# A change to a kernel

A Trainium2 kernel in raw Bass. Each change is traced through the code before it is run; then its result is given, and at the end why.

## The inputs

From the reference program:

~~~python
kernel_name = 'mk_seq_postln_d2_jaxref_r4_633cd6'
~~~

The reference program's inputs, by name, type and shape:

~~~text
L0_attn_x: float32 [4, 1024, 256]
L0_attn_A: float32 [16]
L0_attn_W_b: float32 [16, 256]
L0_attn_b_b: float32 [16]
L0_attn_W_c: float32 [256, 16]
L0_attn_b_c: float32 [256]
L0_attn_D: float32 [256]
L0_attn_W_t: float32 [1, 256]
L0_attn_b_t: float32 [1]
L0_attn_W_o: float32 [256, 256]
L0_attn_b_o: float32 [256]
L0_ffn_Wg: float32 [256, 8]
L0_ffn_W1: float32 [8, 256, 512]
L0_ffn_b1: float32 [8, 512]
L0_ffn_W2: float32 [8, 512, 256]
L0_ffn_b2: float32 [8, 256]
L1_attn_ln_w: float32 [256]
L1_attn_ln_b: float32 [256]
L1_attn_W_qkv: float32 [256, 768]
L1_attn_b_qkv: float32 [768]
L1_attn_W_proj: float32 [256, 256]
L1_attn_b_proj: float32 [256]
L1_ffn_w_gate: float32 [704, 256]
L1_ffn_w_up: float32 [704, 256]
L1_ffn_w_down: float32 [256, 704]
~~~

## The kernel

This version passes the check below. Parts that the changes do not touch are left out, as marked.

~~~python
from contextlib import ExitStack
import numpy as np
import concourse.bass as bass
from concourse import mybir
F32 = mybir.dt.float32
F32R = mybir.dt.float32r
U32 = mybir.dt.uint32
ALU = mybir.AluOpType
ACT = mybir.ActivationFunctionType
AX = mybir.AxisListType
P = 128
B, S, D = 4, 1024, 256
N = 16
TT = S // P
DC = D // P
HALF = 512
NH = S // HALF
E, HID = 8, 512
# ... lines 19 to 23 left out
KT = S // P
STACK = 3 * DH
MROWS = STACK + 2
ROW = 64
LEAD = 12
I = 704
# ... lines 30 to 34 left out
LN_EPS = 1e-5
STEP = float(2 ** 22 + 16)
BIG = 3.0e38
ST = 256
SA = ST // P
TILES = 2 * B * S // ST + E - 1
# ... lines 41 to 44 left out
I32 = mybir.dt.int32
class Flow:
    def __init__(self, sem, per):
        self.sem, self.per, self.seen = sem, per, 0
# ... lines 49 to 56 stand in the diff
    def inc(self, ins, by=1):
        ins.then_inc(self.sem, by)
        self.seen += by
    def wait(self, eng, n):
        eng.wait_ge(self.sem, n)
def transformer(nc, xT, state_cols, WtT, WbT, Wc4, WoT, Dv, bo, sel, Wg, W1, b1, W2, b2, rev,
                lnw_d, lnb_d, Wqkv, bqkv_d, Wproj, bproj, w_gate, w_up, w_down, ident_d, out):
    ctx = ExitStack()
    with ctx:
        def sb(name, shape, dt=F32):
            return ctx.enter_context(nc.sbuf_tensor(name, shape, dt))
        def sem(name):
# ... lines 69 to 85 left out
        X = sb("X", [P, TT, D])
        XT = sb("XT", [P, DC, S])
        st = sb("st", [P, TT, 6])
        mv = sb("mv", [P, TT, 2])
        ve = sb("ve", [P, 2, TT])
        lnv = sb("lnv", [P, 2, TT])
        y0 = sb("y0", [P, 2, TT])
        yt = sb("yt", [P, 2, TT])
        rstd = sb("rstd", [P, 2, TT])
        rt = sb("rt", [P, 6, T2, E])
        r1 = sb("r1", [P, 8, T2])
        rsA = sb("rsA", [P, T2])
# ... lines 98 to 103 stand in the diff
        keep = sb("keep", [P, E * T2])
        count = sb("count", [P, E])
        M2 = sb("M2", [P, E, T2])
        run = sb("run", [P, E * T2])
        rank = sb("rank", [P, E * T2])
        pick = sb("pick", [P, 2, T2, E])
        sv = sb("sv", [P, B, 2, TT])
        svb = sb("svb", [P, 2, TT])
        full = sb("full", [P, E, S * B // ST])
# ... lines 113 to 117 left out
        posb = sb("posb", [P, 2, TT], U32)
# ... lines 119 to 131 left out
        Qs = sb("Qs", [P, NB, S], F32R)
        Ks = sb("Ks", [P, NB, S], F32R)
        Qh = sb("Qh", [P, DC, S], F32R)
        Kh = sb("Kh", [P, DC, S], F32R)
        Ql1 = sb("Ql1", [P, S], F32R)
        Kl1 = sb("Kl1", [P, S], F32R)
        V = sb("V", [P, KT, HEADS, 32])
        Pb = sb("Pb", [P, 2, 4, HALF])
        OT = sb("OT", [P, 4, S])
        MX = sb("MX", [P, 2, 2, TT, 2])
        NM = sb("NM", [P, 2, TT])
        NMs = sb("NMs", [P, 2, 2, TT], F32R)
# ... lines 144 to 150 stand in the diff
        R2 = Vf[:, 0:TT * D].rearrange("p (t d) -> p t d", t=TT)
        Pbf = Pb[:, :, :, :].rearrange("p k g n -> p (k g n)")
        Qhf = Qh[:, :, :].rearrange("p c s -> p (c s)").bitcast(F32)
        Khf = Kh[:, :, :].rearrange("p c s -> p (c s)").bitcast(F32)
        xTb = [v[:, 2 * S * k:2 * S * (k + 1)].rearrange("p (c s) -> p c s", c=DC) for v in (OTf, Pbf) for k in range(2)]
        hh_sb = Kl1[:, :].bitcast(F32)
        aa = Vf[:, 3 * S:4 * S]
        bu = Vf[:, S:2 * S]
        Xa = [X[:, :, :], Qhf.rearrange("p (t d) -> p t d", t=TT)]
        W1t = [Pf[k][:, 0:2 * HID].rearrange("p (c n) -> p c n", c=DC) for k in range(2)]
        W2t = [Pf[k][:, 2 * HID:].rearrange("p (c d) -> p c d", d=D) for k in range(2)]
        Xm = [OTf[:, k * SA * D:(k + 1) * SA * D].rearrange("p (a d) -> p a d", a=SA) for k in range(3)]
        XTm = [OTf[:, (3 + k) * DC * ST:(4 + k) * DC * ST].rearrange("p (c n) -> p c n", c=DC) for k in range(1)]
        HTm = [OTf[:, (2 + k) * HC * ST:(3 + k) * HC * ST].rearrange("p (c n) -> p c n", c=HC) for k in range(2)]
        Ym = [Vf[:, S + k * SA * D:S + (k + 1) * SA * D].rearrange("p (a d) -> p a d", a=SA) for k in range(2)]
        b2t = [Vf[:, 2 * S + k * D:2 * S + (k + 1) * D] for k in range(2)]
        XTm.append(Vf[:, 3 * S:3 * S + DC * ST].rearrange("p (c n) -> p c n", c=DC))
        entry = lambda v, n: v.rearrange("p (n w) -> p n w", n=2 * TT)
        lowhot = [entry(v, P) for v in (OTf[:, 0:2 * S], OTf[:, 2 * S:], Vf[:, 0:2 * S], Vf[:, 2 * S:])]
        highhot = [entry(v[:, 0:2 * TT * COLS], COLS) for v in (
            Khf, XT[:, :, :].rearrange("p c s -> p (c s)"), X[:, :, :].rearrange("p t d -> p (t d)"), Qhf)]
        GT = XT[:, 0, 0:HALF].rearrange("p (c o n) -> p c o n", c=DC, o=DC)
        HmT = XT[:, 1, 0:D].rearrange("p (o n) -> p o n", o=DC)
# ... lines 174 to 183 stand in the diff
        XW = Pf[1][:, TT * D // 2:]
        SGb, Hb, qn_h, qm_h, HQ = (OTf[:, k * I:(k + 1) * I] for k in range(5))
        HT = Pf[1][:, 0:IC * P].rearrange("p (c n) -> p c n", c=IC)
# ... lines 187 to 189 left out
        PS = ctx.enter_context(nc.psum_tensor("PS", [P, 8, HALF], F32))
        def h_dram(name, shape):
            return nc.dram_tensor(name, shape, F32, kind="Internal").ap()
        x_mid = h_dram("x_mid", [B * S, D])
        y_slot = h_dram("y_slot", [TILES * ST, D])
        s_const = sem("s_const")
        s_pro = sem("s_pro")
        s_proA = sem("s_proA")
        s_scan = sem("s_scan")
        s_proT = sem("s_proT")
        s_wq = sem("s_wq")
        s_wld = [sem(f"s_wld{w}") for w in range(3)]
        s_late = sem("s_late")
        s_wqn = sem("s_wqn")
        s_wtr = sem("s_wtr")
        s_wev = sem("s_wev")
        s_one = sem("s_one")
        UN = 2 * TT * 2
# ... lines 208 to 224 stand in the diff
            "tab", "b1", "w1a", "w1b", "w2a", "w2b", "xa", "xb", "xc", "b2a", "b2b", "wgs", "wgc", "gt", "gte", "gw", "hm", "ht", "hte", "hw",
            "tp", "te", "hp", "hr", "yp", "ye", "sta", "stb")}
        spare = {k: sem("s_held_" + k) for k in ("sp", "pool", "act", "dve", "pe")}
        def hold(eng, name):
            eng.sem_inc(spare[name], 1)
# ... lines 230 to 248 left out
        WN = [Khf[0:WP, :].rearrange("p (t k) -> p t k", t=WT),
              XT[:, :, :].rearrange("p c s -> p (c s)")[0:WP, :].rearrange("p (t k) -> p t k", t=WT),
              X[:, :, :].rearrange("p t d -> p (t d)")[:, 0:DC * I].rearrange("p (t k) -> p t k", t=DC)]
        WQ1, WQ2 = Ql1[:, :].bitcast(F32), Kl1[:, :].bitcast(F32)
        turns = []
        for w, wT in enumerate((wgT, wuT)):
# ... lines 255 to 265 left out
        def _(sp):
            def load(dst, src, done=s_const):
                sp.dma_start(dst, src).then_inc(done, 16)
# ... lines 269 to 278 left out
            for b in range(B):
                sp.dma_start(xTb[b], xT.rearrange("(c p) s -> p c s", p=P)[:, :, b * S:(b + 1) * S]).then_inc(s_wq, 16)
# ... lines 281 to 288 left out
            def load_ffn(w, src):
                sp.dma_start(WN[w], src.rearrange("(t p) k -> p t k", p=WP if w < 2 else P)).then_inc(s_wld[w], 16)
            for b in range(B):
                C["xn"].wait(sp, TT * (b + 1))
                C[f"mid{b % 2}"].inc(sp.dma_start(x_mid[b * S:(b + 1) * S, :].rearrange("(t p) d -> p t d", p=P), Xa[b % 2]), by=16)
            C["tab"].wait(sp, 1)
            def load_w1(k):
                e = sp.value_load(tab[0:1, k:k + 1], min_val=0, max_val=E - 1)
                if k >= 2:
                    C["hp"].wait(sp, HC * (k - 1))
                C["w1a" if k % 2 == 0 else "w1b"].inc(sp.dma_start(
                    W1t[k % 2], W1[bass.ds(e, 1), :, :].rearrange("o (c p) n -> p (o c) n", p=P)), by=16)
                return e
            def load_w2(k, e):
                if k >= 2:
                    C["yp"].wait(sp, SA * (k - 1))
                if k == 0:
                    C["ix"].wait(sp, 2)
                C["w2a" if k % 2 == 0 else "w2b"].inc(sp.dma_start(
                    W2t[k % 2], W2[bass.ds(e, 1), :, :].rearrange("o (c p) n -> p (o c) n", p=P)), by=16)
                if k >= 2:
                    C["ye"].wait(sp, k - 1)
                C["b2a" if k % 2 == 0 else "b2b"].inc(sp.dma_start(
                    b2t[k % 2], b2[bass.ds(e, 1), :].to_broadcast([P, D])), by=16)
            def store_y(k):
                C["ye"].wait(sp, k + 1)
                C["sta" if k % 2 == 0 else "stb"].inc(sp.dma_start(
                    y_slot[k * ST:(k + 1) * ST, :].rearrange("(a p) d -> p a d", p=P), Ym[k % 2]), by=16)
            e_now = load_w1(0)
            for k in range(TILES):
# ... lines 319 to 324 left out
                if k in (1, 4, 7):
                    for q in range(2):
                        C[f"mid{q}"].wait(sp, 16 * B // 2)
# ... lines 328 to 330 left out
            sp.wait_ge(s_wev, len(turns))
            sp.wait_ge(s_one, 1)
            for k in range(NB):
                for a in range(2):
                    sp.dma_start(Ks[ROW * a + STACK:ROW * a + MROWS, k, :].bitcast(F32), ones[:, :]).then_inc(s_one, 16)
            with sp.Fori(0, B) as b:
                for p in range(NP):
                    k = p % NB
                    if p == NB:
                        F["qkv"].wait(sp, b, 8)
                    if p >= NB:
                        F["bp"].wait(sp, b, 2 * KT * (p - NB + 1))
                    for dst, high, parts in ((Qs, Qh, (0, 1, 0)), (Ks, Kh, (0, 0, 1))):
                        low = Ql if dst is Qs else Kl
                        if p == 0:
                            F["qkv"].wait(sp, b, 2 if dst is Qs else 4)
                        for a in range(2):
                            h = 2 * p + a
                            c, r = h // CH, (h % CH) * DH
                            hi, lo = high[r:r + DH, c, :].bitcast(F32), low[c][r:r + DH, :].bitcast(F32)
# ... lines 351 to 357 stand in the diff
                                           X[:, :, :]), by=16)
                F["outd"].wait(sp, b, 16)
                sp.sem_inc(F["xfree"].sem, 1)
                F["xfree"].seen += 1
            sp.wait_ge(F["outd"].sem, 16 * B)
        @block.gpsimd
        def _(pool):
# ... lines 365 to 375 left out
            for k in range(TILES):
                if k >= 3:
                    C["tp"].wait(pool, k - 2)
                for a in range(SA):
                    C[("xa", "xb", "xc")[k % 3]].inc(pool.indirect_dma_start(
                        Xm[k % 3][:, a, :], None, x_mid[:, :], bass.IndirectOffsetOnAxis(idx[:, SA * k + a:SA * k + a + 1], 0)), by=16)
# ... lines 382 to 384 left out
            with pool.Fori(0, B) as b:
                F["qsf"].wait(pool, b, 1)
                hold(pool, "pool")
                F["xin"].inc(pool.dma_start(
                    Xin, x_mid.rearrange("(n p) d -> p n d", p=P)[:, bass.ds(b * TT, TT), :]), by=16)
# ... lines 390 to 401 stand in the diff
                    F["sld"].wait(pool, b, turn_slot(p) + 1)
                    if p >= NB:
                        F["bp"].wait(pool, b, 2 * KT * (p - NB + 1))
                    hold(pool, "pool")
                    for a in range(2):
                        for hl in range(2):
                            r, at = ROW * a + STACK + hl, (2 * a + hl) * TT
                            F["mrow"].inc(pool.dma_start(
                                Qs[r:r + 1, p % NB, :].rearrange("o (t q) -> o t q", t=TT).bitcast(F32),
                                MR[at:at + TT, p % 2, :].bitcast(F32)), by=16)
            pool.wait_ge(s_one, 1 + 16 * 2 * NB)
        @block.scalar
        def _(act):
            act.preload_act_table_set("natural_log_exp_and_others")
            act.wait_ge(s_const, N_CONST)
            C["gt"].wait(act, 1)
            C["gte"].inc(act.activation(XT[:, 0, 0:HALF], PS[:, 4, :], ACT.Copy))
            act.wait_ge(s_proT, 1)
            C["hm"].inc(act.activation(Hm, PS[:, 7, 0:D], ACT.Copy))
            act.wait_ge(s_proT, 2)
            act.wait_ge(s_pro, 3)
            act.activation(aa.rearrange('p (h n) -> p h n', h=NH), PS[:, 0:2, :], ACT.Exp, scale=-1.0, bias=cols[:, 6:7]).then_inc(s_proA, 1)
            act.activation(bu.rearrange('p (h n) -> p h n', h=NH), PS[:, 2:4, :], ACT.Identity, bias=cols[:, 2:3]).then_inc(s_proA, 1)
            C["ht"].wait(act, 1)
            C["hte"].inc(act.activation(XT[:, 1, 0:D], PS[:, 6, 0:D], ACT.Copy))
            C["gw"].wait(act, 1)
            C["gw"].inc(act.activation(Gm[:, :, D:DW], PS[:, 5, E:E + DC * E].rearrange("p (c e) -> p c e", c=DC), ACT.Copy))
            C["hw"].wait(act, 1)
            for b in range(B):
                ins = act.activation(Hz[32 * b:32 * b + 32, b, D:DW], PS[32 * b:32 * b + 32, 5, 4 * E:5 * E], ACT.Copy)
            C["hw"].inc(ins)
            act.wait_ge(s_scan, 1)
            act.activation(aa[:, :], aa[:, :], ACT.Exp, scale=cols[:, 0:1]).then_inc(s_proA, 1)
            def normalise(h):
                b, q = h // 2, h // 2 % 2
                C["ve"].wait(act, h + 1)
                C["rs"].inc(act.activation(lnv[:, 0, 0:4], ve[:, 0, 0:4], ACT.Ln))
                C["rs"].wait(act, 2 * h + 1)
                C["rs"].inc(act.activation(y0[:, 0, 0:4], lnv[:, 0, 0:4], ACT.Exp, scale=-0.5))
                C["nm"].wait(act, h + 1)
                if b >= 2 and h % 2 == 0:
                    C[f"mid{q}"].wait(act, 16 * (b // 2))
                for t in range(4):
                    C["xn"].inc(act.activation(Xa[q][:, 4 * (h % 2) + t, :], PS[:, 4 * (h % 2) + t, 0:D], ACT.Identity,
                                               scale=rsA[:, 4 * (h % 4) + t:4 * (h % 4) + t + 1],
                                               bias=nmA[:, 4 * (h % 4) + t:4 * (h % 4) + t + 1]))
            for h in range(2 * B):
                normalise(h)
                if h in (4, 7):
                    C["df"].wait(act, 1 + h // 7)
                    C["ee"].inc(act.activation(r1[:, 5, :], r1[:, 4, :], ACT.Exp))
            act.wait_ge(s_late, N_LATE)
            def x_turned(k):
# ... lines 455 to 457 left out
                C["te"].inc(act.activation(XTm[k % 2], PS[:, 0, :].rearrange("p (c n) -> p c n", c=DC), ACT.Copy))
            x_turned(0)
            C["b1"].wait(act, 1)
            for k in range(TILES):
                if k >= 2:
                    C["yp"].wait(act, SA * (k - 1))
                for hc in range(HC):
                    C["hp"].wait(act, HC * k + hc // 2 * 2 + 2)
                    C["hr"].inc(act.activation(HTm[k % 2][:, hc, :], PS[:, 2 + 2 * (k % 2) + hc // 2, hc % 2 * ST:(hc % 2 + 1) * ST],
                                               ACT.Relu, bias=b1t[:, k, hc:hc + 1]))
                if k + 1 < TILES:
                    x_turned(k + 1)
                if k in w_tile:
                    n = w_tile.index(k)
# ... lines 472 to 490 stand in the diff
                        F["trp"].wait(act, b, base + u + 1)
                        dst = XT[:, c, th * HALF:(th + 1) * HALF]
                        if scale is None:
                            ins = act.activation(dst, PS[:, u, :], ACT.Copy)
                        else:
# ... lines 496 to 504 stand in the diff
                    c, w, th = u // 4, (u % 4) // 2, u % 2
# ... lines 506 to 519 stand in the diff
                            n = 2 * (KT * p + kt) + qh
                            F["bp"].wait(act, b, n + 1)
                            if n >= 4:
                                F["pv"].wait(act, b, (n - 4) // 2 + 1)
                            F["ex"].inc(act.activation(Pb[:, kt % 2, 2 * qh:2 * qh + 2, :],
                                                       PS[:, 2 * qh:2 * qh + 2, :], ACT.Exp, scale=0.25))
                        if kt == 0 and p > 0:
                            evac_o(p - 1)
                evac_o(NP - 1)
                for n in range(TT):
                    t = tile_of(n)
                    F["mp"].wait(act, b, n + 1)
                    for c in range(DC):
# ... lines 533 to 541 stand in the diff
                        F["xt"].inc(act.activation(XT[:, c, th * HALF:(th + 1) * HALF], PS[:, 4 * th + c, :], ACT.Copy))
                turned_half(0)
                act.preload_act_table_set("silu_and_others")
                def silu(t):
                    F["gup"].wait(act, b, t + 1)
                    if t:
                        F["hh"].wait(act, b, t)
                    F["sg"].inc(act.activation(SGb.rearrange("p (a n) -> p a n", a=2), PS[:, 0:2, 0:IH], ACT.Silu))
                silu(0)
                turned_half(1)
# ... lines 552 to 567 stand in the diff
            for b in range(B):
                for c in range(DC):
                    pe.matmul(PS[32 * b:32 * b + 32, 7, 0:D], wc_sb[:, c, :], wo_sb[:, c, :], start=(c == 0), stop=False)
                ins = pe.matmul(PS[32 * b:32 * b + 32, 7, 0:D], sel_sb[:, :], bo_sb[:, :], start=False, stop=True)
# ... lines 572 to 581 left out
            for m, w in enumerate((wt_sb, wb_sb)):
# ... lines 583 to 606 left out
            def state_out(h):
# ... lines 608 to 610 left out
                for q in range(4):
                    if h >= 2:
                        C["xn"].wait(pe, 4 * (h - 2) + q + 1)
# ... lines 614 to 621 left out
            def ranks(g):
                h = 4 + 2 * g
                C["mk"].wait(pe, g + 1)
                C["xn"].wait(pe, 4 * h + 2)
# ... lines 626 to 644 left out
            def x_turn(k):
                pe.wait_ge(C[("xa", "xb", "xc")[k % 3]].sem, 16 * SA * (k // 3 + 1))
# ... lines 647 to 652 left out
            def first_layer(k):
                C["te"].wait(pe, k + 1)
                pe.wait_ge(C["w1a" if k % 2 == 0 else "w1b"].sem, 16 * (k // 2 + 1))
# ... lines 656 to 663 left out
            def second_layer(k):
                C["hr"].wait(pe, HC * (k + 1))
                pe.wait_ge(C["w2a" if k % 2 == 0 else "w2b"].sem, 16 * (k // 2 + 1))
# ... lines 667 to 674 left out
            for k in range(TILES):
# ... lines 676 to 680 left out
                if k in w_tile:
# ... lines 682 to 685 left out
                    for p0, p1, at, src, w in turns[n][0]:
                        ins = pe.transpose(PS[p0:p1, 1, at:at + w], src, ident[0:w, 0:w])
# ... lines 688 to 690 left out
            with pe.Fori(0, B) as b:
                def turn(src, base, wait):
                    for u in range(4):
                        c, th = u // 2, u % 2
                        for q in range(4):
                            t = 4 * th + q
                            if c == 0 and wait is not None:
                                F["zn"].wait(pe, b, wait + t + 1)
                            ins = pe.transpose(PS[:, u, q * P:(q + 1) * P], src[:, t, c * P:(c + 1) * P], ident[:, :])
                        F["trp"].inc(ins)
                turn(ZN, 0, 0)
                F["xt"].wait(pe, b, 4)
# ... lines 703 to 710 left out
                def values(t):
                    if t >= 2:
                        F["vv"].wait(pe, b, t - 1)
                    for kc in range(DC):
                        ins = pe.matmul(PS[:, 7 - 4 * (t % 2), 0:D], XT[:, kc, t * P:(t + 1) * P], wqkv[:, kc, 2 * D:3 * D],
                                        start=(kc == 0), stop=(kc == DC - 1))
                    F["vp"].inc(ins)
                def score_max(n):
# ... lines 719 to 725 left out
                    rows = slice(ROW * a, ROW * a + STACK)
# ... lines 727 to 744 left out
                def transposed_scores(p, kt, qh):
# ... lines 746 to 748 left out
                    for a in range(2):
                        rows = slice(ROW * a, ROW * a + MROWS)
# ... lines 751 to 753 left out
                def weigh(m):
                    p, kt = m // KT, m % KT
                    if kt == 0 and p:
                        F["ov"].wait(pe, b, p)
# ... lines 758 to 771 left out
                F["vm"].wait(pe, b, 1)
                maxima(UN + LEAD)
                for m in range(NP * KT):
# ... lines 775 to 777 left out
                    ahead = UN + LEAD + 4 * m
# ... lines 779 to 786 left out
                F["ov"].wait(pe, b, NP)
# ... lines 788 to 842 left out
                F["xt"].wait(pe, b, 6)
                gate_up(0)
                turn_half(1)
                F["xt"].wait(pe, b, 8)
# ... lines 847 to 858 left out
        def _(dve):
# ... lines 860 to 899 left out
            def norm(h):
# ... lines 901 to 907 left out
                C["ve"].inc(dve.tensor_scalar(ve[:, 0, 0:4], mv[:, 0:4, 1], LN_EPS, None, ALU.add))
                C["lc"].inc(dve.tensor_copy(rt[:, 0, 4 * (h % 4):4 * (h % 4) + 4, :], PS[:, 4 * (h % 2):4 * (h % 2) + 4, D:DW]))
                C["rs"].wait(dve, 2 * h + 2)
# ... lines 911 to 915 left out
                C["nm"].inc(dve.scalar_tensor_tensor(nmA[:, 4 * (h % 4):4 * (h % 4) + 4], mv[:, 0:4, 0], -1.0, r, ALU.mult, ALU.mult))
# ... lines 917 to 921 left out
            def choose(g):
# ... lines 923 to 934 left out
                pro(dve.tensor_tensor(one(4), one(1), one(0), ALU.subtract))
                C["df"].inc(dve.tensor_tensor(one(4), one(4), rsA[:, :], ALU.mult))
            def place(g):
                C["rk"].wait(dve, g + 1)
                pro(dve.tensor_tensor_scan(run[:, :], keep[:, :], PS[:, 1, DW:DW + E * T2], 0.0, ALU.mult, ALU.add))
                C["rd"].inc(dve.tensor_tensor(rank[:, :], PS[:, 0, DW:DW + E * T2], run[:, :], ALU.add))
                C["rd"].wait(dve, g + 1)
                pro(dve.tensor_tensor(et(rank), et(rank), count[:, :].unsqueeze(2).to_broadcast([P, E, T2]), ALU.add))
                pro(dve.tensor_tensor(count[:, :], count[:, :], et(run)[:, :, T2 - 1], ALU.add))
                for k in range(2):
                    pro(dve.tensor_tensor(pick[:, k, :, :], et(rank).rearrange("p e t -> p t e"), a(4 + k), ALU.mult))
                bb = slice(2 * g, 2 * g + 2)
                for k in range(2):
                    pro(dve.tensor_copy(which[:, bb, k, :], one(2 + k).rearrange("p (b t) -> p b t", t=TT)))
                    pro(dve.tensor_reduce(posr[:, bb, k, :], pick[:, k, :, :].rearrange("p (b t) e -> p b t e", t=TT), AX.X, ALU.add))
# ... lines 950 to 952 left out
                if g == 0:
                    dve.sem_inc(C["lw"].sem, 1)
                    C["lw"].seen += 1
            def weights(g):
                C["ee"].wait(dve, g + 1)
                bb = slice(2 * g, 2 * g + 2)
                w = lambda k: one(k).rearrange("p (b t) -> p b t", t=TT)
                pro(dve.tensor_scalar(one(6), one(5), 1.0, None, ALU.add))
                pro(dve.reciprocal(sv[:, bb, 0, :], w(6)))
                pro(dve.tensor_tensor(sv[:, bb, 1, :], w(5), sv[:, bb, 0, :], ALU.mult))
# ... lines 963 to 968 left out
            def high_hot(b):
# ... lines 970 to 972 left out
                C["ah"].inc(dve.tensor_tensor(highhot[b], lane[:, 0:COLS].unsqueeze(1).to_broadcast([P, n, COLS]),
                                              high[:, b, :, :].rearrange("p k t -> p (k t)").unsqueeze(2).to_broadcast([P, n, COLS]),
# ... lines 975 to 988 left out
            ke = lambda v: v.unsqueeze(1).to_broadcast([P, TILES, E])
            kk = lane[:, 0:TILES].unsqueeze(2).to_broadcast([P, TILES, E])
            NB16 = S * B // ST
            pro(dve.tensor_tensor(full[:, :, :], count[:, :].unsqueeze(2).to_broadcast([P, E, NB16]),
                                  bounds[:, :].unsqueeze(1).to_broadcast([P, E, NB16]), ALU.is_gt))
            pro(dve.tensor_reduce(tiles_of[:, :], full[:, :, :], AX.X, ALU.add))
            pro(dve.tensor_tensor_scan(upto[:, :], ones_sq[:, 0:E], tiles_of[:, :], 0.0, ALU.mult, ALU.add))
            pro(dve.tensor_tensor(shift[:, :], upto[:, :], tiles_of[:, :], ALU.subtract))
            pro(dve.tensor_scalar(shift[:, :], shift[:, :], float(ST), None, ALU.mult))
            entries = B * 2 * TT
            te = lambda v: v.unsqueeze(1).to_broadcast([P, entries, E])
            wide = rt[:, 0:entries * E // (T2 * E), :, :].rearrange("p k t e -> p (k t) e")
            flat = lambda v: v[:, :, :, :].rearrange("p b k t -> p (b k t)")
            pro(dve.tensor_tensor(wide, flat(which).unsqueeze(2).to_broadcast([P, entries, E]), te(rev_sb[:, 0, :]), ALU.is_equal))
            pro(dve.tensor_tensor(wide, wide, te(shift[:, :]), ALU.mult))
            pro(dve.tensor_reduce(flat(which), wide, AX.X, ALU.add))
            pro(dve.tensor_tensor(flat(posr), flat(posr), flat(which), ALU.add))
            pro(dve.tensor_copy(flat(posy), flat(posr)))
            C["py"].seen += 1
            dve.sem_inc(C["py"].sem, 1)
# ... lines 1009 to 1012 left out
            pro(dve.tensor_reduce(tv[:, :], past[:, :, 0:E - 1], AX.X, ALU.add))
            pro(dve.tensor_copy(tab[:, :], tv[0:1, :]))
            dve.sem_inc(C["tab"].sem, 1)
# ... lines 1016 to 1020 left out
            pro(dve.tensor_tensor(hot[:, :, 1:E - 1], past[:, :, 0:E - 2], past[:, :, 1:E - 1], ALU.subtract))
            pro(dve.tensor_scalar(hot[:, :, 0], past[:, :, 0], -1.0, 1.0, ALU.mult, ALU.add))
# ... lines 1023 to 1025 left out
            for e in range(E):
                dst = tmp1 if e else b1t
                pro(dve.tensor_tensor(dst[:, :, :], hot[:, :, e].unsqueeze(2).to_broadcast([P, TILES, HC]),
                                      b1_sb[:, e * HC:(e + 1) * HC].unsqueeze(1).to_broadcast([P, TILES, HC]), ALU.mult))
                if e:
                    pro(dve.tensor_tensor(b1t[:, :, :], b1t[:, :, :], tmp1[:, :, :], ALU.add))
            dve.sem_inc(C["b1"].sem, 1)
            def quant(src, parts, n, dst, xn, m):
                nb = n // BLK
                v3 = lambda t: t.rearrange("p (k w) -> p k w", w=BLK)
                bc = lambda t: t[0:parts, 0:nb].unsqueeze(2).to_broadcast([parts, nb, BLK])
                yield dve.tensor_reduce(qmx[0:parts, 0:nb], v3(src), AX.X, ALU.max, apply_absolute_value=True)
# ... lines 1038 to 1040 left out
                yield dve.tensor_tensor(v3(xn), v3(src), bc(qin), ALU.mult)
                yield dve.tensor_scalar(m.bitcast(U32), xn.bitcast(U32), 0x7FFFFFFF, None, ALU.bitwise_and)
                yield dve.tensor_scalar(m, m, 1.0, STEP, ALU.max, ALU.mult)
                yield dve.tensor_tensor(xn, xn, m, ALU.add)
                yield dve.tensor_tensor(xn, xn, m, ALU.subtract)
                yield dve.tensor_tensor(v3(dst), v3(xn), bc(qsc), ALU.mult)
# ... lines 1047 to 1058 left out
            for k in range(TILES):
# ... lines 1060 to 1062 left out
                dve.wait_ge(C["b2a" if k % 2 == 0 else "b2b"].sem, 16 * (k // 2 + 1))
                if k >= 2:
                    dve.wait_ge(C["sta" if k % 2 == 0 else "stb"].sem, 16 * (k // 2))
                C["ye"].inc(dve.tensor_tensor(Ym[k % 2], PS[:, 6 + k % 2, :].rearrange("p (a d) -> p a d", a=SA),
                                              b2t[k % 2].unsqueeze(1).to_broadcast([P, SA, D]), ALU.add))
# ... lines 1068 to 1119 stand in the diff
                    hi, lo = ((Kh, Kl) if w else (Qh, Ql))
                    sl = slice(th * HALF, (th + 1) * HALF)
                    F["qkv"].inc(dve.scalar_tensor_tensor(lo[c][:, sl], PS[:, u % 4, :], bqkv[:, w * DC + c:w * DC + c + 1],
                                                          hi[:, c, sl].bitcast(F32), ALU.add, ALU.subtract))
                    F["qkv"].wait(dve, b, u + 1)
                def row_maxima(lo, hi):
                    for n in range(lo, hi):
# ... lines 1127 to 1130 left out
                        F["sld"].inc(dve.tensor_reduce(MX[:, p % 2, a, t, kh:kh + 1], PS[:, slot_bank(i), :], AX.X, ALU.max))
                def negated_maxima(p):
                    F["sld"].wait(dve, b, unit_slot(UN * (p + 1) - 1) + 1)
                    link(dve.tensor_reduce(NM[:, :, :], MX[:, p % 2, :, :, :], AX.X, ALU.max, negate=True))
                    link(dve.tensor_copy(NMs[:, :, 0, :], NM[:, :, :]))
                    F["nms"].inc(dve.tensor_tensor(NMs[:, :, 1, :], NM[:, :, :], NMs[:, :, 0, :].bitcast(F32), ALU.subtract))
# ... lines 1137 to 1148 left out
                    if p + 1 < NP:
                        row_maxima(UN * (p + 1) + 4, UN * (p + 2))
                def proj_add(n):
                    t = tile_of(n)
# ... lines 1153 to 1158 stand in the diff
                    F["dp"].wait(dve, b, t + 1)
                    F["dr"].inc(dve.tensor_tensor(R2[:, t, :], PS[:, 6 + t % 2, 0:D], X[:, t, :], ALU.add))
                for n in range(TT):
                    i, qh = n // 2, n % 2
# ... lines 1163 to 1166 left out
                    link(dve.reciprocal(rc[:, qh, :], heads[:, :, qh, DH]))
                    if n >= 2:
                        F["mp"].wait(dve, b, n - 1)
                    F["on"].inc(dve.tensor_tensor(ON[n % 2].rearrange("p (h d) -> p h d", d=DH), heads[:, :, qh, 0:DH],
                                                  rc[:, qh, :].unsqueeze(2).to_broadcast([P, HEADS, DH]), ALU.mult))
                    if n >= 2:
                        proj_add(n - 2)
# ... lines 1174 to 1184 stand in the diff
                    for q, ins in enumerate(quant(Xf[:, sl], P, n, XQ[:, sl], XW, XQ[:, sl])):
                        if q < 9:
                            link(ins)
                        else:
                            F["xq"].inc(ins)
                for t in range(TT):
                    F["sg"].wait(dve, b, t + 1)
# ... lines 1192 to 1198 stand in the diff
                        ffn_add(t - 2)
                    for q, ins in enumerate(quant(Hb, P, I, HQ, qn_h, qm_h)):
                        if q < 9:
                            link(ins)
                            if q == 8 and t:
# ... lines 1204 to 1215 stand in the diff
           L1_ffn_w_gate, L1_ffn_w_up, L1_ffn_w_down):
    import concourse.bacc as bacc
    from concourse.bass_utils import run_bass_kernel_spmd
# ... lines 1219 to 1222 left out
    first = np.tile(np.concatenate([zeros(N), np.ones(N, np.float32)]), B)
    arrays = dict(
        xT=f(L0_attn_x).reshape(B * S, D).T,
        state_cols=np.stack([pad(L0_attn_A), pad(L0_attn_b_t), pad(L0_attn_b_b), first], 1),
# ... lines 1227 to 1253 left out
    out = nc.dram_tensor("out", (B * S, D), F32, kind="ExternalOutput").ap()
    transformer(nc, out=out, **handles)
    r = run_bass_kernel_spmd(nc, [arrays], core_ids=[0])
    return r.results[0]["out"].reshape(B, S, D)
~~~

## The check

Each version is built for the chip and then run in the instruction-level simulator with its race detector on. The run must end, and the outputs must be finite and agree with the reference within bounds. A version can fail by a data race, a semaphore race, a deadlock, NaN or inf, wrong values, a read of memory that it has not written, or a refusal by the build. The simulator fills memory that was never written with NaN and refuses most reads of bytes that still belong to an earlier tile. The race detector takes semaphore waits and drains, with what follows from them, as order. Queue order serves between TensorE's matmuls and transposes, except in the row-tile case below; on another engine it does not order a compute instruction's write after an earlier compute instruction's read, whatever the distance. It also counts as data races, when nothing orders them, two engines on one PSUM bank and 32-partition quadrant, reads included; two matmuls from different row tiles of one tiling mode into one bank and quadrant; and two Pool instructions in which different Q7 cores both read or both write the same 16 partitions, the cores being counted from each operand's start partition. A wait on an engine's compute instruction covers its earlier compute instructions. Most reads of SBUF or PSUM bytes last written under another tensor's name are refused, padding included.

## Change 1, to the kernel above

~~~diff
--- before.py
+++ after.py
@@ -49,8 +49,8 @@
     def inc(self, ins, times=1, by=1):
         ins.then_inc(self.sem, by)
         self.seen += times * by
-    def wait(self, eng, b, n):
-        eng.wait_ge(self.sem, b * self.per + n)
+    def wait(self, eng, b, n, ahead=0):
+        eng.wait_ge(self.sem, b * self.per + (ahead * self.per + n))
 class Count:
     def __init__(self, sem):
         self.sem, self.seen = sem, 0
@@ -98,6 +98,12 @@
         nmA = sb("nmA", [P, T2])
         wgc = sb("wgc", [P, DC, E])
         nmr = sb("nmr", [P, 2, TT])
+        vl = sb("vl", [P, TT])
+        ll = sb("ll", [P, TT])
+        yl = sb("yl", [P, TT])
+        tl = sb("tl", [P, TT])
+        rl = sb("rl", [P, TT])
+        nl = sb("nl", [P, TT])
         below = sb("below", [P, P])
         ones_sq = sb("ones_sq", [P, P])
         bounds = sb("bounds", [P, S * B // ST])
@@ -144,7 +150,6 @@
         MR = sb("MR", [4 * TT, 2, P], F32R)
         ones = sb("ones", [2, S])
         rc = sb("rc", [P, 2, HEADS])
-        R = OT[:, 0:2, :].rearrange("p g s -> p (g s)").rearrange("p (t d) -> p t d", t=TT)
         Vf = V[:, :, :, :].rearrange("p k h c -> p (k h c)")
         OTf = OT[:, :, :].rearrange("p g s -> p (g s)")
         Pf = [Pb[:, k, :, :].rearrange("p g n -> p (g n)") for k in range(2)]
@@ -174,10 +179,10 @@
         Hm = XT[:, 1, D:2 * D]
         Xin = Vf[:, 2 * S:4 * S].rearrange("p (t d) -> p t d", t=TT)
         Y1, Y2 = (v.rearrange("p (t d) -> p t d", t=TT) for v in (Qhf, Khf))
+        R, ZN = Xin, Y2
         OP = OTf.rearrange("p (u n) -> p u n", u=NP)
         Ql = [OT[:, 3, :], Ql1[:, :]]
         Kl = [OT[:, 2, :], Kl1[:, :]]
-        ZN = OTf[:, 2 * S:4 * S].rearrange("p (t d) -> p t d", t=TT)
         ON = [Pb[:, k, 0, 0:D] for k in range(2)]
         MT = XT
         XQ = Pf[0]
@@ -208,17 +213,18 @@
         SLOTS = NP * UN + NP
         STK = 16 * 12
         flows = dict(
-            **{f"gat{g}": 16 * 4 for g in range(4)}, xin=16, cp=1, svc=1, y1=TT, y2=TT,
-            ve=3, rs=6, nm=3, zn=TT, xn=TT * 2, xd=TT, vm=1, trp=4 + 4, xt=4 + 4,
+            **{f"gat{g}": 16 * 4 for g in range(4)}, xin=16, cp=1, svc=1, y1=2 * TT, y3=TT // 2, y2=TT // 2,
+            ve=1, rs=2, nm=1, vel=2, rsl=4, nml=2, zn=TT, xn=TT, xa=TT, xd=TT, vm=1, trp=4 + 4, xt=4 + 4,
             qkp=8, qka=8, qkv=8, vp=TT, vv=TT, **{f"stk{k}": NP // NB * STK for k in range(NB)}, mrow=16 * 4 * NP,
             slp=SLOTS, sld=SLOTS, nms=NP,
             bp=2 * KT * NP, ex=2 * KT * NP, pv=KT * NP, ov=NP,
             op=TT // 2, on=TT, mp=TT, mt=TT, pr=TT, rr=TT,
             xq=2, gup=TT, sg=TT, hh=TT, hq=TT, htp=TT, htv=TT, dp=TT, dr=TT,
-            outd=16, xfree=1, qsf=1, chain=0,
+            outd=16, xfree=1, qsf=1, ahead=0, chain=0,
         )
         F = {k: Flow(sem("f_" + k), v) for k, v in flows.items()}
-        CHAIN = 136
+        CHAIN, AHEAD = 130, 9
+        F["ahead"].per = AHEAD
         F["chain"].per = CHAIN
         C = {k: Count(sem("c_" + k)) for k in (
             "l0", "ve", "rs", "nm", "xn", "lc", "rd", "df", "ee", "mk", "rk", "ah", "lw", "lh", "ix", "py", "mid0", "mid1",
@@ -351,7 +357,7 @@
                             for row, part in enumerate(parts):
                                 at = ROW * a + row * DH
                                 F[f"stk{k}"].inc(sp.dma_start(dst[at:at + DH, k, :].bitcast(F32), lo if part else hi), by=16)
-                F["xn"].wait(sp, b, 2 * TT)
+                F["xa"].wait(sp, b, TT)
                 F["xd"].wait(sp, b, TT)
                 hold(sp, "sp")
                 F["outd"].inc(sp.dma_start(out.rearrange("(n p) d -> p n d", p=P)[:, bass.ds(b * TT, TT), :],
@@ -390,12 +396,31 @@
                 F["cp"].inc(pool.tensor_copy(posb[:, :, :], posy[:, bass.ds(b, 1), :, :].rearrange("p o k t -> p (o k) t")))
                 F["cp"].wait(pool, b, 1)
                 hold(pool, "pool")
-                for t in range(TT):
-                    for k, dst in enumerate((Y1, Y2)):
-                        F[f"gat{t // 2}"].inc(pool.indirect_dma_start(
-                            dst[:, t, :], None, y_slot[:, :], bass.IndirectOffsetOnAxis(posb[:, k, t:t + 1], 0)), by=16)
-                F["y2"].wait(pool, b, TT)
-                F["zn"].wait(pool, b, 1)
+                F["svc"].inc(pool.tensor_copy(svb[:, :, :], sv[:, bass.ds(b, 1), :, :].rearrange("p o k t -> p (o k) t")))
+                def combine(g):
+                    F["svc"].wait(pool, b, 1)
+                    F["xin"].wait(pool, b, 16)
+                    F[f"gat{g}"].wait(pool, b, 64)
+                    hold(pool, "pool")
+                    for t in (2 * g, 2 * g + 1):
+                        for k, y in enumerate((Y1, Y2)):
+                            F["y1"].inc(pool.tensor_scalar(y[:, t, :], y[:, t, :], svb[:, k, t:t + 1], None, ALU.mult))
+                    F["y1"].wait(pool, b, 4 * g + 4)
+                    hold(pool, "pool")
+                    rows = slice(2 * g, 2 * g + 2)
+                    F["y3"].inc(pool.tensor_tensor(Y1[:, rows, :], Y1[:, rows, :], Y2[:, rows, :], ALU.add))
+                    F["y3"].wait(pool, b, g + 1)
+                    hold(pool, "pool")
+                    F["y2"].inc(pool.tensor_tensor(R[:, rows, :], Y1[:, rows, :], Xin[:, rows, :], ALU.add))
+                for g in range(TT // 2):
+                    for t in (2 * g, 2 * g + 1):
+                        for k, dst in enumerate((Y1, Y2)):
+                            F[f"gat{g}"].inc(pool.indirect_dma_start(
+                                dst[:, t, :], None, y_slot[:, :], bass.IndirectOffsetOnAxis(posb[:, k, t:t + 1], 0)), by=16)
+                    if g:
+                        combine(g - 1)
+                combine(TT // 2 - 1)
+                F["xn"].wait(pool, b, TT)
                 hold(pool, "pool")
                 F["vm"].inc(pool.memset(V[:, :, :, DH:32], 1.0))
                 for p in range(NP):
@@ -472,19 +497,28 @@
                     _, dst, rows, width = turns[n]
                     act.wait_ge(s_wtr, n + 1)
                     act.activation(dst, PS[0:rows, 1, 0:width], ACT.Copy).then_inc(s_wev, 1)
-            def evac_o(p):
-                F["pv"].wait(act, b, KT * (p + 1))
-                F["ov"].inc(act.activation(OP[:, p, :], PS[:, 7, :], ACT.Copy))
-            with act.Fori(0, B) as b:
-                def ln_root(i, w):
-                    F["ve"].wait(act, b, i + 1)
-                    F["rs"].inc(act.activation(lnv[:, 0:w, :], ve[:, 0:w, :], ACT.Ln))
-                    F["rs"].wait(act, b, 2 * i + 1)
-                    F["rs"].inc(act.activation(y0[:, 0:w, :], lnv[:, 0:w, :], ACT.Exp, scale=-0.5))
-                    F["nm"].wait(act, b, i + 1)
-                def scaled(dst, src, w, t):
-                    return act.activation(dst[:, t, :], src[:, t, :], ACT.Identity, scale=rstd[:, w, t:t + 1],
-                                          bias=nmr[:, w, t:t + 1])
+            def ahead_norm(b, ahead):
+                F["ve"].wait(act, b, 1, ahead)
+                F["rs"].inc(act.activation(lnv[:, :, :], ve[:, :, :], ACT.Ln))
+                F["rs"].wait(act, b, 1, ahead)
+                F["rs"].inc(act.activation(y0[:, :, :], lnv[:, :, :], ACT.Exp, scale=-0.5))
+                F["nm"].wait(act, b, 1, ahead)
+                hold(act, "act")
+                for t in range(TT):
+                    F["zn"].inc(act.activation(ZN[:, t, :], R[:, t, :], ACT.Identity, scale=rstd[:, 1, t:t + 1], bias=nmr[:, 1, t:t + 1]))
+            def sequence(b, more):
+                def evac_o(p):
+                    F["pv"].wait(act, b, KT * (p + 1))
+                    F["ov"].inc(act.activation(OP[:, p, :], PS[:, 7, :], ACT.Copy))
+                def late_norm(i):
+                    F["vel"].wait(act, b, i + 1)
+                    F["rsl"].inc(act.activation(ll[:, :], vl[:, :], ACT.Ln))
+                    F["rsl"].wait(act, b, 2 * i + 1)
+                    F["rsl"].inc(act.activation(yl[:, :], ll[:, :], ACT.Exp, scale=-0.5))
+                    F["nml"].wait(act, b, i + 1)
+                    hold(act, "act")
+                    for t in range(TT // 2, TT):
+                        F["xa"].inc(act.activation(X[:, t, :], R2[:, t, :], ACT.Identity, scale=rl[:, t:t + 1], bias=nl[:, t:t + 1]))
                 def turned(base, scale=None):
                     for u in range(4):
                         c, th = u // 2, u % 2
@@ -496,9 +530,6 @@
                             ins = act.activation(dst, PS[:, u, :], ACT.Identity, scale=lnw[:, c:c + 1],
                                                  bias=lnb[:, c:c + 1])
                         F["xt"].inc(ins)
-                ln_root(0, 2)
-                for t in range(TT):
-                    F["zn"].inc(scaled(ZN, R, 1, t))
                 turned(0, scale=True)
                 for u in range(8):
                     F["qkp"].wait(act, b, u + 1)
@@ -506,14 +537,14 @@
                     dst = (Kh if w else Qh)[:, c, th * HALF:(th + 1) * HALF]
                     F["qka"].inc(act.activation(dst, PS[:, u % 4, :], ACT.Identity,
                                                 bias=bqkv[:, w * DC + c:w * DC + c + 1]))
+                F["xfree"].wait(act, b, 1)
+                hold(act, "act")
+                for t in range(TT):
+                    F["xn"].inc(act.activation(X[:, t, :], R[:, t, :], ACT.Identity, scale=rstd[:, 0, t:t + 1], bias=nmr[:, 0, t:t + 1]))
                 for t in range(TT):
                     F["vp"].wait(act, b, t + 1)
                     F["vv"].inc(act.activation(V[:, t, :, 0:DH], PS[:, 7 - 4 * (t % 2), 0:D].rearrange("p (h d) -> p h d", d=DH),
                                                ACT.Copy))
-                F["xfree"].wait(act, b, 1)
-                hold(act, "act")
-                for t in range(TT):
-                    F["xn"].inc(scaled(X, R, 0, t))
                 for p in range(NP):
                     for kt in range(KT):
                         for qh in range(2):
@@ -533,9 +564,7 @@
                         ins = act.activation(MT[:, c, t * P:(t + 1) * P], PS[:, 4 + n % 2, c * P:(c + 1) * P],
                                              ACT.Identity, bias=bqkv[:, 2 * DC + c:2 * DC + c + 1])
                     F["mt"].inc(ins)
-                ln_root(1, 1)
-                for t in range(TT // 2, TT):
-                    F["xn"].inc(scaled(X, R2, 0, t))
+                late_norm(0)
                 def turned_half(th):
                     for c in range(DC):
                         F["trp"].wait(act, b, 4 + 2 * th + c + 1)
@@ -552,16 +581,21 @@
                 for t in range(TT):
                     if t + 1 < TT:
                         silu(t + 1)
+                    else:
+                        act.preload_act_table_set("natural_log_exp_and_others")
                     F["htp"].wait(act, b, t + 1)
                     if t:
                         F["dp"].wait(act, b, t)
                     act.activation(HT[:, 0:4, :], PS[:, 4, :].rearrange("p (c n) -> p c n", c=4), ACT.Copy)
                     act.activation(HT[:, 4, :], PS[:, 5, 0:P], ACT.Copy)
                     F["htv"].inc(act.activation(HT[0:I - 5 * P, 5, :], PS[0:I - 5 * P, 5, P:2 * P], ACT.Copy))
-                act.preload_act_table_set("natural_log_exp_and_others")
-                ln_root(2, 1)
-                for t in range(TT // 2, TT):
-                    F["xn"].inc(scaled(X, R2, 0, t))
+                if more:
+                    ahead_norm(b, 1)
+                late_norm(1)
+            ahead_norm(0, 0)
+            with act.Fori(0, B - 1) as b:
+                sequence(b, True)
+            sequence(B - 1, False)
         @block.tensor
         def _(pe):
             pe.wait_ge(s_const, N_CONST)
@@ -1068,52 +1102,55 @@
             dve.wait_ge(s_wev, len(turns))
             dve.sem_inc(F["qsf"].sem, 1)
             dve.sem_inc(F["xfree"].sem, 1)
-            with dve.Fori(0, B) as b:
+            def row_statistics(src, rows, link):
+                for t in rows:
+                    ins = dve.bn_stats(st[:, t, :], src[:, t, :])
+                link(ins)
+                hold(dve, "dve")
+                for t in rows:
+                    ins = dve.bn_aggr(mv[:, t, :], st[:, t, :])
+                link(ins)
+            def linked(b, flow, count, ahead=0):
+                def link(ins):
+                    count[0] += 1
+                    F[flow].inc(ins)
+                    F[flow].wait(dve, b, count[0], ahead)
+                return link
+            def ahead_statistics(b, ahead, link, rows):
+                F["y2"].wait(dve, b, (rows[-1] + 1) // 2, ahead)
+                hold(dve, "dve")
+                row_statistics(R, rows, link)
+            def ahead_norm(b, ahead, link):
+                link(dve.tensor_scalar(ve[:, 1, :], mv[:, :, 1], 1.0 + LN_EPS, LN_EPS * LN_EPS, ALU.mult, ALU.add))
+                F["ve"].inc(dve.tensor_scalar(ve[:, 0, :], mv[:, :, 1], LN_EPS, None, ALU.add))
+                F["rs"].wait(dve, b, 2, ahead)
+                link(dve.tensor_tensor(yt[:, :, :], y0[:, :, :], y0[:, :, :], ALU.mult))
+                link(dve.tensor_tensor(yt[:, :, :], yt[:, :, :], ve[:, :, :], ALU.mult))
+                link(dve.tensor_scalar(yt[:, :, :], yt[:, :, :], -0.5, 1.5, ALU.mult, ALU.add))
+                link(dve.tensor_tensor(rstd[:, :, :], yt[:, :, :], y0[:, :, :], ALU.mult))
+                F["nm"].inc(dve.scalar_tensor_tensor(nmr[:, :, :], mv[:, :, 0].unsqueeze(1).to_broadcast([P, 2, TT]), -1.0,
+                                                     rstd[:, :, :], ALU.mult, ALU.mult))
+            halves = (range(0, TT // 2), range(TT // 2, TT))
+            def sequence(b, more):
                 links = [0]
-                def link(ins):
-                    links[0] += 1
-                    F["chain"].inc(ins)
-                    F["chain"].wait(dve, b, links[0])
-                def statistics(src, ready):
-                    for t in range(TT):
-                        if ready:
-                            ready(t)
-                        ins = dve.bn_stats(st[:, t, :], src[:, t, :])
-                        if t % 4 == 3:
-                            link(ins)
-                            hold(dve, "dve")
-                            for q in range(t - 3, t + 1):
-                                ins = dve.bn_aggr(mv[:, q, :], st[:, q, :])
-                    link(ins)
-                def layer_norm(i, src, ready, w=1):
-                    statistics(src, ready)
-                    if w == 2:
-                        link(dve.tensor_scalar(ve[:, 1, :], mv[:, :, 1], 1.0 + LN_EPS, LN_EPS * LN_EPS, ALU.mult, ALU.add))
-                    F["ve"].inc(dve.tensor_scalar(ve[:, 0, :], mv[:, :, 1], LN_EPS, None, ALU.add))
-                    F["rs"].wait(dve, b, 2 * i + 2)
+                link = linked(b, "chain", links)
+                steps = [0]
+                step = linked(b, "ahead", steps, 1)
+                def layer_norm(i, src):
+                    for rows in halves:
+                        row_statistics(src, rows, link)
+                    F["vel"].inc(dve.tensor_scalar(vl[:, :], mv[:, :, 1], LN_EPS, None, ALU.add))
+                    F["rsl"].wait(dve, b, 2 * i + 2)
                     if i:
-                        F["xn"].wait(dve, b, TT // 2 * (i + 1))
-                    link(dve.tensor_tensor(yt[:, 0:w, :], y0[:, 0:w, :], y0[:, 0:w, :], ALU.mult))
-                    link(dve.tensor_tensor(yt[:, 0:w, :], yt[:, 0:w, :], ve[:, 0:w, :], ALU.mult))
-                    link(dve.tensor_scalar(yt[:, 0:w, :], yt[:, 0:w, :], -0.5, 1.5, ALU.mult, ALU.add))
-                    link(dve.tensor_tensor(rstd[:, 0:w, :], yt[:, 0:w, :], y0[:, 0:w, :], ALU.mult))
-                    F["nm"].inc(dve.scalar_tensor_tensor(nmr[:, 0:w, :], mv[:, :, 0].unsqueeze(1).to_broadcast([P, w, TT]), -1.0,
-                                                         rstd[:, 0:w, :], ALU.mult, ALU.mult))
-                    if i:
-                        for t in range(TT // 2):
-                            F["xd"].inc(dve.tensor_scalar(X[:, t, :], src[:, t, :], mv[:, t, 0:1], rstd[:, 0, t:t + 1],
-                                                          ALU.subtract, ALU.mult))
-                F["svc"].inc(dve.tensor_copy(svb[:, :, :], sv[:, bass.ds(b, 1), :, :].rearrange("p o k t -> p (o k) t")))
-                F["svc"].wait(dve, b, 1)
-                F["xin"].wait(dve, b, 16)
-                for t in range(TT):
-                    if t % 2 == 0:
-                        F[f"gat{t // 2}"].wait(dve, b, 64)
-                    F["y1"].inc(dve.scalar_tensor_tensor(R[:, t, :], Y1[:, t, :], svb[:, 0, t:t + 1], Xin[:, t, :], ALU.mult, ALU.add))
-                for t in range(TT):
-                    F["y1"].wait(dve, b, t + 1)
-                    F["y2"].inc(dve.scalar_tensor_tensor(R[:, t, :], Y2[:, t, :], svb[:, 1, t:t + 1], R[:, t, :], ALU.mult, ALU.add))
-                layer_norm(0, R, lambda t: F["y2"].wait(dve, b, t + 1), 2)
+                        F["xa"].wait(dve, b, TT // 2)
+                    link(dve.tensor_tensor(tl[:, :], yl[:, :], yl[:, :], ALU.mult))
+                    link(dve.tensor_tensor(tl[:, :], tl[:, :], vl[:, :], ALU.mult))
+                    link(dve.tensor_scalar(tl[:, :], tl[:, :], -0.5, 1.5, ALU.mult, ALU.add))
+                    link(dve.tensor_tensor(rl[:, :], tl[:, :], yl[:, :], ALU.mult))
+                    F["nml"].inc(dve.scalar_tensor_tensor(nl[:, :], mv[:, :, 0], -1.0, rl[:, :], ALU.mult, ALU.mult))
+                    for t in range(TT // 2):
+                        F["xd"].inc(dve.tensor_scalar(X[:, t, :], src[:, t, :], mv[:, t, 0:1], rl[:, t:t + 1],
+                                                      ALU.subtract, ALU.mult))
                 for u in range(8):
                     c, w, th = u // 4, (u % 4) // 2, u % 2
                     F["qka"].wait(dve, b, u + 1)
@@ -1153,6 +1190,7 @@
                     F["pr"].wait(dve, b, n + 1)
                     if n == 0:
                         F["xn"].wait(dve, b, TT)
+                        hold(dve, "dve")
                     F["rr"].inc(dve.scalar_tensor_tensor(R2[:, t, :], X[:, t, :], 2.0, PS[:, 6 + n % 2, 0:D],
                                                          ALU.mult, ALU.add))
                 def ffn_add(t):
@@ -1174,11 +1212,11 @@
                 proj_add(TT - 2)
                 proj_add(TT - 1)
                 F["rr"].wait(dve, b, TT)
-                layer_norm(1, R2, None)
+                layer_norm(0, R2)
                 Xf = X[:, :, :].rearrange("p t d -> p (t d)")
                 n = TT * D // 2
                 for h in range(2):
-                    (F["xn"] if h else F["xd"]).wait(dve, b, TT // 2 * (1 + 2 * h))
+                    (F["xa"] if h else F["xd"]).wait(dve, b, TT // 2)
                     sl = slice(h * n, (h + 1) * n)
                     if h:
                         F["xq"].wait(dve, b, h)
@@ -1192,7 +1230,7 @@
                     F["hh"].inc(dve.tensor_tensor(Hb.rearrange("p (a n) -> p a n", a=2), PS[:, 2:4, 0:IH],
                                                   SGb.rearrange("p (a n) -> p a n", a=2), ALU.mult))
                     F["hh"].wait(dve, b, t + 1)
-                    if t == 1:
+                    if t == 1 and more:
                         dve.sem_inc(F["qsf"].sem, 1)
                         F["qsf"].seen += 1
                     if t >= 2:
@@ -1204,12 +1242,25 @@
                                 F["htp"].wait(dve, b, t)
                         else:
                             F["hq"].inc(ins)
+                    if more and t >= TT - 2:
+                        ahead_statistics(b, 1, step, halves[t - TT + 2])
+                if more:
+                    ahead_norm(b, 1, step)
                 ffn_add(TT - 2)
                 ffn_add(TT - 1)
                 F["dr"].wait(dve, b, TT)
-                layer_norm(2, R2, None)
-                assert links[0] == CHAIN
-        assert all(f.seen == f.per for f in F.values())
+                layer_norm(1, R2)
+                assert links[0] == CHAIN, links
+                assert not more or steps[0] == AHEAD, steps
+            first = [0]
+            step = linked(0, "ahead", first)
+            for rows in halves:
+                ahead_statistics(0, 0, step, rows)
+            ahead_norm(0, 0, step)
+            with dve.Fori(0, B - 1) as b:
+                sequence(b, True)
+            sequence(B - 1, False)
+        assert all(f.seen in (f.per, 2 * f.per) for f in F.values())
 def kernel(L0_attn_x, L0_attn_A, L0_attn_W_b, L0_attn_b_b, L0_attn_W_c, L0_attn_b_c, L0_attn_D, L0_attn_W_t,
            L0_attn_b_t, L0_attn_W_o, L0_attn_b_o, L0_ffn_Wg, L0_ffn_W1, L0_ffn_b1, L0_ffn_W2, L0_ffn_b2,
            L1_attn_ln_w, L1_attn_ln_b, L1_attn_W_qkv, L1_attn_b_qkv, L1_attn_W_proj, L1_attn_b_proj,
~~~

### Trace

1. Hunks in order.
 - `Flow.wait` gains `ahead`, adding `ahead * per`.
 - Six [P, TT] tensors `vl, ll, yl, tl, rl, nl` appear.
 - `R` moves from `OT[0:2]` to `Xin` (`Vf[2S:4S]`). `ZN` moves from `OTf[2S:4S]` to `Y2` (`Kh`).
 - Flows: `y1`=16, `y3`=4, `y2`=4, `ve/rs/nm`=1/2/1; new `vel/rsl/nml`=2/4/2, `xn`=8, `xa`=8, `ahead`=9; `CHAIN`=130.
 - SP waits `xa` instead of the second half of `xn`.
 - Pool copies `svb`, combines the gathered rows, then waits `xn` before the memset of `V`.
 - ACT gets `ahead_norm` and `sequence`; `xn` moves before `vv`; the table preload moves to t=7.
 - DVE gets ahead statistics at t=6 and 7, and `Fori(0, B - 1)` plus one unrolled sequence.
 - The final assert accepts `per` or `2 * per`.

2. Counts. `combine` runs 4 times: `y1` 4·4=16, `y3` 4, `y2` 4. `ahead` takes 2 links per half, so 4, plus `ve[:, 1]` and four Newton steps: 9. The old layer norms used 3+1+4, 3+4 and 3+4 = 22 links of 136, leaving 114. The new ones use 4+4 twice = 16, giving 130, which matches `CHAIN`.

3. The build assert. ACT and DVE trace `sequence` twice, so their flows reach 2·per. `ve`, `rs`, `nm`, `zn` and `ahead` are traced once before the loop and once in the `more` body, also 2·per. `qsf` is counted only under `more`, so 1. Pool, SP and PE keep one body. The assert holds.

4. Wait values. For b=0 in the loop, ahead `y2` waits are 4+2 and 4+4; for b=2 they are 14 and 16, and the Pool total is 16. `ahead` goes to 9 before the loop, then b·9+9+n up to 36. `qsf` starts at 1 and gains one in sequences 0..2, reaching the 4 that Pool needs at b=3. The unrolled sequence uses the integer b=3.

5. Does Pool read finished data? `combine(g)` waits `svc`, `xin` 16 and all 64 of `gat{g}`, the full count for four DMAs. The scaling writes `Y1`/`Y2`, `y1` is waited at 4g+4, `y3` at g+1, then `y2` adds `Xin` into `R`. All operands are SBUF and start at partition 0, so each core keeps its partitions. The `svb` rewrite follows the previous `y1` waits. `sv` is written by DVE before the initial `qsf`, whose increment follows DVE's own waits; some of those lines are left out. Each tie is explicit, as the Trainium skill on GPSIMD asks of consecutive Pool instructions that cross cores.

6. ACT's `xn` reads `R` in `Vf[2048:4096]`, and later `vv` writes `V[:, t]`, where t=4..7 are those bytes. ACT queue order does not order this write after a read. Is there a tie? `vv(0)` and `vv(1)` write `Vf[0:1024]`, outside `R`. PE's `values(t)` has `if t >= 2: F["vv"].wait(pe, b, t - 1)`, so `vp` 3 follows completion of `vv(0)`, which covers all earlier ACT work including the eight `xn`. ACT's `vv(2)` and later wait for `vp` 3 or more. The overlap is ordered.

7. Pool's memset covers columns DH:32 of all of `V`, both `R` and the old `R2`. `F["xn"].wait(pool, b, TT)` covers `xn` and `zn`; DVE's `bn_stats` of `R` precedes `nm`, hence `zn`. For `R2`, `xn` follows `xfree`, which follows SP's waits on `xa` and `xd` of the previous sequence. The memset and `vv` touch disjoint columns.

8. `ZN` in `Kh`: the writes wait for `nm`, behind DVE, behind `y2`, and `y2` completion covers the `y3` reads of `Y2`. PE transposes wait for `zn`. `qka` overwrites `Kh` at u=2,3 only after `qkp`, which is behind those transposes and `xt` 4. `Y1` in `Qh` follows the same path.

9. The next `Xin` load overwrites `R`. It waits for `qsf`, raised at t=1 of the FFN. By then DVE has passed `F["xn"].wait(dve, b, TT)` in `proj_add`, and attention has finished with `V`. The lower half holds `R2`, disjoint.

10. Shared `st` and `mv`: ahead statistics at t=6 overwrite them while the first late norm's `xd` operations read `mv`. DVE waited for `xd` 4 in the h=0 trip of the quant loop. In the other direction, `nm`'s instruction reads `mv` without a direct wait, but `F["dr"].wait(dve, b, TT)` on later DVE instructions precedes `layer_norm(1)`.

11. `rstd` and `nmr` are rewritten for b+1 while ACT's `xn` read them: the `xn` wait of step 9 serves. `rl` and `nl` at i=1 are protected by `F["xa"].wait(dve, b, TT // 2)`. At the next i=0, `xn` completion covers ACT's earlier `xa`. `vl`, `yl` and `ll` alternate through `vel`, `rsl` and `nml`. Every new tensor is written before it is read.

12. `X` and `R2`: `xa`(0) writes `X[4:8]` after `nml`, which follows `rr` 8. `ffn_add` rewrites `R2` after DVE's `xd` 4 and `xa` 4 waits. `xa`(1) follows `dr` 8. The output DMA waits for both `xa` 8 and `xd` 8.

13. PE can now begin b+1 before DVE finishes b. Transposes write banks 0–3; `zn` comes after the last silu (banks 0,1) and after DVE's last `hh` (banks 2,3). DVE may still read banks 6 and 7 in `ffn_add(6)` and `ffn_add(7)`, and `values(0)` writes bank 7. Between them stand eight `qkp` groups over `u % 4` banks. A reuse wait on `qkv` would put PE after DVE's `layer_norm(1)`, but those PE lines are left out. DVE's `qkv` reads of the four banks make such a wait the natural reading; the printed lines show no collision.

14. Can it hang? DVE at t=6 needs `y2` of b+1; Pool needs `qsf` from t=1, already given, and its attention work of b is past. DVE then waits for `rs`, which ACT emits after `htv(7)`. That needs `htp` 8 and `dp` 7; `hq` of t=7 and `dr` 6 are already issued. ACT next waits for `nm`, then `vel` 2, matching DVE's order. `xn` needs `xfree` from SP, which needs `xa` and `xd` of the previous sequence and then the completion of its output DMA (`outd`). No cycle.

15. The preload at t=7 follows `silu(7)`, issued at t=6; only Copy work, Ln and Exp come after. The combination changes only the order of fp32 roundings. SBUF grows by 192 bytes of data per partition and semaphores by six.

16. No fault appears on the printed lines. The riskiest new access is `vv` over the bytes of `R`, closed by `F["vv"].wait(pe, b, t - 1)` at t ≥ 2. The remaining doubt is bank 7 between `ffn_add(7)` and `values(0)`, behind unseen PE lines. The forecast is a pass.

Verdict before the run: it passes the check (chance of passing: 80 in 100).

### Result

The version passed the check. It also gave the right result on a Trainium2 chip.

## Why change 1 passed

A near version failed with a data race:

~~~text
PsumBankConflict: PSUM bank conflict (core 0): Activation READ(PS) and the earlier PE WRITE(PS) both use PSUM bank 7, partitions 0-31, and nothing orders them: the earlier instruction is PE instruction #4470 and engine Activation is only synchronized with PE instructions through #4468.
Prior Instruction I-6066 :  PE Matmult wait:S[f_ex]>=R[PE_tmp_6056] out=[dt.float32@PS_set+3584:[[4096, 32], [1, 512]]] in=[dt.float32@Pb_set+2048:[[4096, 128], [1, 512]], dt.float32@V_set+3584:[[4096, 128], [1, 32]]] start_tensor_calc=False stop_tensor_calc=True tile_size=(128, 32) tile_position=(0, 0) 
[cut]
~~~

From that version to this one:

~~~diff
--- before.py
+++ after.py
@@ -498,7 +498,4 @@
                     act.wait_ge(s_wtr, n + 1)
                     act.activation(dst, PS[0:rows, 1, 0:width], ACT.Copy).then_inc(s_wev, 1)
-            def evac_o(p):
-                F["pv"].wait(act, b, KT * (p + 1))
-                F["ov"].inc(act.activation(OP[:, p, :], PS[:, 7, :], ACT.Copy))
             def ahead_norm(b, ahead):
                 F["ve"].wait(act, b, 1, ahead)
@@ -511,4 +508,7 @@
                     F["zn"].inc(act.activation(ZN[:, t, :], R[:, t, :], ACT.Identity, scale=rstd[:, 1, t:t + 1], bias=nmr[:, 1, t:t + 1]))
             def sequence(b, more):
+                def evac_o(p):
+                    F["pv"].wait(act, b, KT * (p + 1))
+                    F["ov"].inc(act.activation(OP[:, p, :], PS[:, 7, :], ACT.Copy))
                 def late_norm(i):
                     F["vel"].wait(act, b, i + 1)
~~~

The easiest place to break is a helper shared by the looped and the unrolled sequence. Here `evac_o` is defined inside `def sequence(b, more):`, so `F["pv"].wait(act, b, KT * (p + 1))` uses that call's own `b`. For `sequence(B - 1, False)` this is 3, so the wait starts from 3·64 = 192 and adds 8·(p+1).

In the near version `evac_o` stood outside `sequence`. Its `b` was the enclosing function's name, bound by `with act.Fori(0, B - 1) as b:`. Inside the loop that is the right value. In the unrolled last sequence it still names the finished loop's variable instead of 3.

The message fits: the prior instruction is a PE matmul waiting on `f_ex` and writing `PS_set+3584`, which is 7·512, bank 7, partitions 0-31. The Activation READ(PS) of bank 7 is `PS[:, 7, :]` in `evac_o`. ACT was synchronized only through PE #4468, not #4470, so the `pv` wait did not cover the last matmuls. The message does not print the ACT instruction or the register's value after the loop. That `evac_o` took the loop's `b` follows from the diff, which moves nothing else; that its value was too small is inferred.

The deciding rule is Python name binding, visible in the code. That two engines must be ordered on one PSUM bank and quadrant comes from the Trainium skill's PSUM page.

The trace in hindsight. The forecast was right, but no step examines whether helpers use `sequence`'s `b`; step 1 omits the move of `evac_o`, the near version's fault. Steps 2 to 4 and 6 carry the pass.

Step 8 is false in "`qka` overwrites `Kh` at u=2,3": `w = (u % 4) // 2` gives u=2, 3, 6 and 7, each still behind `qkp`.

Step 15 is false in "only Copy work, Ln and Exp come after": Identity activations follow too, eight `zn` when `more` and four `xa`.

Steps 5 and 13 rested on left-out lines; step 13 guessed a `qkv` reuse wait. The passing run settles bank 7 between `ffn_add` and `values(0)` for the checker. The chip run shows a right result, not that order.

To carry over. When a loop body is turned into a function called both with a loop register and with a constant for a peeled last trip, check that every helper whose wait uses the index takes it from that function, not from an enclosing name the loop last bound.
